# A change to a kernel

A Trainium2 kernel in raw Bass. Each change is traced through the code before it is run; then its result is given, and at the end why.

## The inputs

From the reference program:

~~~python
kernel_name = 'mk_cond_resid_d2_seqx_r4_64bf8c'
~~~

The reference program's inputs, by name, type and shape:

~~~text
x: float32 [16, 256, 512]
cond_2048: float32 [16, 512]
L0_cond_W_emb: float32 [512, 1024]
L0_cond_b_emb: float32 [1024]
L0_cond_g_norm: float32 [512]
L0_cond_W_qkv: float32 [512, 1536]
L0_cond_g_q: float32 [32]
L0_cond_g_k: float32 [32]
L0_cond_W_out: float32 [512, 512]
L1_cond_W_ih: float32 [512, 1536]
L1_cond_W_hh: float32 [512, 1536]
L1_cond_b_ih: float32 [1536]
L1_cond_b_hh: float32 [1536]
~~~

## The kernel

This version passes the check below. Parts that the changes do not touch are left out, as marked.

~~~python
from contextlib import ExitStack
import concourse.bass as bass
from concourse import mybir
F32 = mybir.dt.float32
F32R = mybir.dt.float32r
BF16 = mybir.dt.bfloat16
ALU = mybir.AluOpType
ACT = mybir.ActivationFunctionType
AXX = mybir.AxisListType.X
NB = 16
T = 256
D = 512
NH = 16
DH = 32
KC = 4
ST = 8
NT = T // ST
EPS = 1e-6
ADDR = 16512
class Sem:
    def __init__(self, handle):
        self.h = handle
        self.n = 0
    def up(self, k):
        self.n += k
        return (self, self.n)
class Queues:
    def __init__(self):
        self.q = {}
    def put(self, engine, fn, waits, sem, k):
        tok = sem.up(k) if sem is not None else None
        self.q.setdefault(engine, []).append((list(waits), fn, sem, k))
        return tok
    def emit(self, engine, eng):
        reached = {}
        for waits, fn, sem, k in self.q.get(engine, []):
            for tok in waits:
                if tok is None:
                    continue
# ... lines 40 to 43 left out
            ins = fn(eng)
            if sem is not None:
                ins.then_inc(sem.h, k)
def cond_resid_kernel(nc, x, cond, W_emb, b_emb, g_norm, W_qkv, g_q, g_k, W_out, W_ih, W_hh, b_ih, b_hh, out):
    gscr = nc.dram_tensor("gscr", [NT, 128, 4, 3, 128], F32, kind="Internal").ap()
    xscr = nc.dram_tensor("xscr", [T, NB, D], F32, kind="Internal").ap()
    with ExitStack() as ctx:
        def sem(name):
            return Sem(ctx.enter_context(nc.semaphore(name)))
        Q = Queues()
        def pe(fn, *waits, inc=None):
            return Q.put("pe", fn, waits, inc, 1)
        def dve(fn, *waits, inc=None):
            return Q.put("dve", fn, waits, inc, 1)
        def act(fn, *waits, inc=None):
            return Q.put("act", fn, waits, inc, 1)
        before = [None]
        def pool(fn, *waits, inc):
            before[0] = Q.put("pool", fn, [before[0], *waits], inc, 1)
            return before[0]
        def dma(dst, src, *waits, inc):
            return Q.put("sp", lambda e: e.dma_start(dst, src), waits, inc, 16)
        arena = ctx.enter_context(nc.sbuf_tensor("arena", [128, 207 * 1024 // 4], F32))
        base = [ADDR]
        def sb(name, shape, dt=F32):
            n = 2 if dt == BF16 else 4
            for k in shape[1:]:
                n *= k
            h = nc.alloc_sbuf_tensor_at(name, shape, dt, offset=base[0])
            base[0] += (n + 31) // 32 * 32
            assert base[0] <= ADDR + 207 * 1024, name
            return h[:]
        ident = sb("ident", [128, 128])
        Aff = sb("Aff", [128, KC, NB])
        Shf = sb("Shf", [128, KC, NB])
        condT = sb("condT", [128, KC, NB])
        vT = sb("vT", [128, 14])
        gqs = sb("gqs", [128, 1])
# ... lines 82 to 94 left out
        bsum = sb("bsum", [128, 128], BF16)
        bias = sb("bias", [128, 3 * D])
# ... lines 97 to 99 left out
        a_st = base[0]
        st = [(sb(f"kst{e}", [128, 4, 2, KC, 128], F32R), sb(f"qst{e}", [128, 4, 2, KC, 128], F32R)) for e in range(2)]
        a_kh = base[0]
        kh, kl, qh, ql = (sb(n, [128, 2, KC, 128], F32R) for n in ("kh", "kl", "qh", "ql"))
        a_xf = base[0]
        xf = sb("xf", [128, KC, T])
        a_xh = base[0]
        xh = sb("xh", [128, KC, T], F32R)
        xl = sb("xl", [128, KC, T], F32R)
        a_xb = base[0]
        xb = sb("xb", [128, 2, D])
        raw = sb("raw", [128, 2, D])
        wout = sb("wout", [128, KC, D])
        oT = sb("oT", [128, 2, KC, T])
        xres = sb("xres", [128, 2, D])
        x1s = sb("x1s", [128, 2, D])
        V = sb("V", [128, 2, 2, D])
        sq = sb("sq", [128, 2, D])
        P = sb("P", [128, 2, 4, T])
        PT = sb("PT", [128, 4, 2, 128])
        base[0] = a_st
        wemb = sb("wemb", [128, KC, 2 * D])
        wstage = sb("wstage", [128, KC, 3 * D])
        cnat = sb("cnat", [NB, D])
        vnat = sb("vnat", [14, 128])
        assert base[0] <= a_kh
        base[0] = a_w
        whh = sb("whh", [128, KC, 3 * D])
        wih = sb("wih", [128, KC, 3 * D])
        assert base[0] <= a_st
        GI = sb("GI", [128, 2, ST, 4, 128])
        assert base[0] <= a_st + 2 * 16384
        base[0] = a_kh
        nat = sb("nat", [128, 2, 3 * D])
        x1T = sb("x1T", [128, 2, KC, 128])
        assert base[0] <= a_xf
        x1n = sb("x1n", [128, 2, D])
        assert base[0] <= a_xh
        outG = sb("outG", [128, 2, ST, 128])
        assert base[0] <= a_xb
        hG = sb("hG", [128, 2, 128])
        hT = sb("hT", [128, 128])
        bhn = sb("bhn", [128, 128])
        v_r, v_u, v_v, v_w, v_n, v_z, v_d = (sb(f"v{k}", [128, 128]) for k in range(7))
        assert base[0] <= a_xb + 8192
        bhh = outG.rearrange("p e s f -> p (e s f)")[:, 0:3 * D]
        ps = ctx.enter_context(nc.psum_tensor("ps", [128, 8, 512], F32))
        pS = [ps[:, 2 * e:2 * e + 2, :].rearrange("p a (j t) -> p (a j) t", t=T) for e in range(2)]
        pP = ps[:, 4:6, :].rearrange("p a (j k t) -> p (a j) k t", j=2, k=2)
        pO = [ps[:, 6, 128 * e:128 * e + 128] for e in range(2)]
        pR = [ps[:, 6, 256 + 128 * e:384 + 128 * e] for e in range(2)]
        pM = ps[:, 7, :]
        (s_lc, s_lwe, s_lw, s_lwo, s_x, s_xr, s_id, s_cT, s_cTs, s_ss, s_aff, s_ws, s_wi, s_ssx, s_rx, s_xs, s_xT, s_xn,
         s_xh, s_xlo, s_qkv, s_raw, s_sq, s_red, s_rq, s_nrm, s_qT, s_qTs, s_kTs, s_kst, s_qst, s_v, s_S, s_mx, s_ex, s_ri,
         s_rb, s_P, s_pa, s_pd, s_rT, s_pv, s_o, s_op, s_x1) = (
            sem(n) for n in ("s_lc s_lwe s_lw s_lwo s_x s_xr s_id s_cT s_cTs s_ss s_aff s_ws s_wi s_ssx s_rx s_xs s_xT s_xn "
# ... lines 156 to 158 left out
        xtok = {}
        def x_load(b):
            xtok["x"] = dma(xb, x[b].rearrange("(i p) d -> p i d", p=128), xtok.get("xT"), inc=s_x)
        x_load(0)
        dma(cnat, cond, inc=s_lc)
        dma(vnat[0:8, :], b_emb.rearrange("(c p) -> c p", p=128), inc=s_lc)
        dma(vnat[8:12, :], g_norm.rearrange("(c p) -> c p", p=128), inc=s_lc)
        for j in range(4):
            dma(vnat[12:13, 32 * j:32 * j + 32], g_q.rearrange("(o p) -> o p", o=1), inc=s_lc)
            t_cs = dma(vnat[13:14, 32 * j:32 * j + 32], g_k.rearrange("(o p) -> o p", o=1), inc=s_lc)
        t_we = dma(wemb, W_emb.rearrange("(c p) n -> p c n", p=128), inc=s_lwe)
        t_wl = [dma(wstage[:, :, g * D:(g + 1) * D], W_qkv[:, g * D:(g + 1) * D].rearrange("(c p) n -> p c n", p=128), inc=s)
                for g, s in ((1, s_lw), (0, sem("s_lw0")), (2, sem("s_lw2")))]
        t_wo = dma(wout, W_out.rearrange("(c p) n -> p c n", p=128), inc=s_lwo)
        t_id0 = pool(lambda e: e.memset(ident, 0.0), inc=s_id)
        t_id = pool(lambda e: e.affine_select(out=ident, in_=ident, compare_op=ALU.not_equal, fill=1.0,
                                              base=0, pattern=[[-1, 128]], channel_multiplier=1), t_id0, inc=s_id)
        t_mh = pool(lambda e: e.memset(mh, -0.5), inc=s_id)
        def x_square(b):
            for i in range(2):
                r = sqn[0] % 2
                sqn[0] += 1
                xtok["ssx"] = act(lambda e, i=i, r=r: e.activation(sq[:, r, :], xb[:, i, :], ACT.Square,
                                                                   accum_out=ssx[:, i:i + 1]),
                                  xtok["x"], sqfree.get(r), xtok.get("rx"), inc=s_ssx)
                sqfree[r] = xtok["ssx"]
            t = pool(lambda e: e.tensor_scalar(msx, ssx, 1.0 / D, EPS, ALU.mult, ALU.add),
                     xtok["ssx"], xtok.get("rx"), inc=s_rx)
            xtok["rx"] = pool(lambda e: e.tensor_tensor(rx, msx, mh[:, 0:2], ALU.pow),
                              t, t_mh, xtok.get("xs"), inc=s_rx)
        def x_scale(b):
            for i in range(2):
                xtok["xs"] = dve(lambda e, i=i: e.tensor_scalar(xb[:, i, :], xb[:, i, :], rx[:, i:i + 1], None, ALU.mult),
                                 xtok["rx"], inc=s_xs)
        misc = {"free": []}
        def x_transpose(b, half):
            v = pM.rearrange("p (c t) -> p c t", c=2)
            waits = [xtok["xs"], t_id, *misc["free"]]
            for k in range(2):
                for i in range(2):
                    c = 2 * half + k
                    last = k == 1 and i == 1
                    tok = pe(lambda e, k=k, i=i, c=c: e.transpose(v[:, k, 128 * i:128 * i + 128],
                                                                  xb[:, i, 128 * c:128 * c + 128], ident),
                             *waits, inc=s_xT if last else None)
            if half:
                xtok["xT"] = tok
# ... lines 206 to 217 left out
        sqfree = {}
        rawn = [0]
        rawfree = {}
# ... lines 221 to 223 left out
        stok = {}
        used = {}
        def project(b, i, g):
            waits = [xtok["xn"], t_ws[g], *misc["free"]]
            m = slice(128 * i, 128 * i + 128)
            n = slice(g * D, (g + 1) * D)
            for c in range(KC):
                for k, (xp, wp) in enumerate(((xh, wqh), (xl, wqh), (xh, wql))):
                    tok = pe(lambda e, c=c, k=k, xp=xp, wp=wp: e.matmul(pM, xp[:, c, m], wp[:, c, n],
                                                                        start=(c == 0 and k == 0),
                                                                        stop=(c == KC - 1 and k == 2)),
                             *waits, inc=s_qkv if (c, k) == (KC - 1, 2) else None)
            xtok["qkv"] = tok
            if g == 2:
# ... lines 238 to 257 left out
        def normalize(b, i, g):
            r, t1, t5 = gtok[(b, i, g)]
            rv = raw[:, r, :].rearrange("p (h d) -> p h d", d=DH)
            t6 = dve(lambda e: e.tensor_tensor(rv, rv, rq[:, r, :].unsqueeze(2).to_broadcast([128, NH, DH]), ALU.mult),
                     t1, t5, inc=s_nrm)
            redfree[("n", r)] = t6
            gtok[(b, i, g)] = (r, t6)
        def turn(b, i, g):
            r, t6 = gtok.pop((b, i, g))
            v = pM.rearrange("p (c t) -> p c t", c=KC)
            waits = [t6, t_id, *misc["free"]]
            for c in range(KC):
                tok = pe(lambda e, c=c: e.transpose(v[:, c, :], raw[:, r, 128 * c:128 * c + 128], ident),
                         *waits, inc=s_qT if c == KC - 1 else None)
            rawfree[r] = tok
            if g == 0:
# ... lines 274 to 282 left out
        def stack(b, g):
            for r in range(4):
                src = ((qh, ql)[r // 2], (kh, kl)[r % 2])[g]
                for j in range(4):
                    t = dma(st[b % 2][1 - g][32 * r:32 * r + 32, j].bitcast(F32), src[32 * j:32 * j + 32].bitcast(F32), gtok[("t", g)],
                            used.get(("S", b - 2)), *t_pre, inc=(s_qst, s_kst)[g])
            stok["qk"[g]] = t
            ready.setdefault(b, []).append(t)
        NU = NB * 8
        at = {}
        def unit(U):
            return U // 8, U % 4, (U % 8) // 4
        def a_scores(U):
            b, c, i = unit(U)
            e2 = U % 2
            kst, qst = st[b % 2]
            for j in range(4):
                tok = pe(lambda e, j=j: e.matmul(pS[e2][:, j, :], qst[:, j, i, c, :], kst[:, j, :, c, :],
                                                 start=True, stop=True),
                         *ready[b], at.get(("ex", U - 2)), inc=s_S if j == 3 else None)
            at[("S", U)] = tok
            if U % 8 == 7:
                used[("S", b)] = tok
            at[("mx", U)] = dve(lambda e: e.tensor_reduce(nmx[:, e2, :], pS[e2], AXX, ALU.max, negate=True),
                                tok, at.get(("ex", U - 2)), inc=s_mx)
        def a_exp(U):
            e2 = U % 2
            for j in range(4):
                tok = act(lambda e, j=j: e.activation(P[:, e2, j, :], pS[e2][:, j, :], ACT.Exp, bias=nmx[:, e2, j:j + 1],
                                                      accum_out=rsum[:, e2, j:j + 1]),
                          at[("mx", U)], at.get(("T", U - 2)), at.get(("ri", U - 2)), inc=s_ex if j == 3 else None)
            at[("ex", U)] = tok
            at[("ri", U)] = dve(lambda e: e.reciprocal(rinv[:, e2, :], rsum[:, e2, :]), tok, at.get(("rb", U - 2)), inc=s_ri)
            at[("rb", U)] = dve(lambda e: e.tensor_copy(rB[:, e2, :].rearrange("p (j d) -> p j d", j=4),
                                                        rinv[:, e2, :].unsqueeze(2).to_broadcast([128, 4, DH])),
                                at[("ri", U)], at.get(("rT", U - 2)), inc=s_rb)
        def a_turn(U):
            e2 = U % 2
            for j in range(4):
                for k in range(2):
# ... lines 323 to 330 left out
            at[("pd", U)] = dve(lambda e: e.tensor_copy(PT[:, 2:4, :, :], pP[:, 2:4, :, :]), at[("T", U)],
                                at.get(("pv", U - 1)), inc=s_pd)
            at[("rc", U)] = act(lambda e: e.copy(rTs[:, e2, :], pR[e2]), at[("rT", U)], at.get(("o", U - 2)), inc=s_pa)
        def a_out(U):
            b, c, i = unit(U)
            e2 = U % 2
            for k in range(2):
                for j in range(4):
                    h = 4 * c + j
                    tok = pe(lambda e, j=j, k=k, h=h: e.matmul(pO[e2][32 * j:32 * j + 32, :],
                                                               V[:, b % 2, k, 32 * h:32 * h + 32], PT[:, j, k, :],
                                                               start=(k == 0), stop=(k == 1)),
                             at[("rc", U)], at[("pd", U)], at.get(("o", U - 1)),
                             inc=s_pv if (j, k) == (3, 1) else None)
            at[("pv", U)] = tok
            if U % 8 == 7:
                used[("pv", b)] = tok
            at[("o", U)] = dve(lambda e: e.tensor_tensor(oT[:, b % 2, c, 128 * i:128 * i + 128], pO[e2], rTs[:, e2, :],
                                                         ALU.mult),
                               tok, at[("rc", U)], used.get(("op", b - 2, i)), inc=s_o)
        def r_load(b):
            xtok["r"] = dma(xres, x[b].rearrange("(i p) d -> p i d", p=128), used.get(("x1", b - 1)), inc=s_xr)
        def out_proj(b, i):
            waits = [at[("o", 8 * b + 4 * i + 3)], t_wi, *misc["free"]]
            for c in range(KC):
                tok = pe(lambda e, c=c: e.matmul(pM, oT[:, b % 2, c, 128 * i:128 * i + 128], wout[:, c, :],
                                                 start=(c == 0), stop=(c == KC - 1)),
                         *waits, inc=s_op if c == KC - 1 else None)
            used[("op", b, i)] = tok
            t = dve(lambda e: e.tensor_tensor(x1s[:, i, :], pM, xres[:, i, :], ALU.add), tok, xtok["r"],
                    used.get(("xo", i)), inc=s_x1)
            misc["free"] = [t]
            if i:
                used[("x1", b)] = t
            used[("xo", i)] = dma(xscr[128 * i:128 * i + 128, b, :], x1s[:, i, :], t, inc=s_xo[i])
# ... lines 366 to 424 left out
        def slots(b):
            n, m = b + 1, b + 2
            s = {k: [] for k in range(16)}
            def place(k, f, *a):
                s[k].append(lambda: f(*a))
            if m < NB:
# ... lines 431 to 443 left out
            place(3, r_load, b)
            place(11, out_proj, b, 0)
            if m < NB:
                place(6, x_square, m)
                place(10, x_scale, m)
                place(12, x_transpose, m, 0)
                place(14, x_transpose, m, 1)
            if m == NB:
                place(13, b_load)
            if n == NB:
                place(1, b_clear)
                place(8, b_prepare)
                place(12, first_turn)
                for g in range(3):
                    place(13 + g, first_gate, g)
            return s
        (s_bl, s_bb, s_bz, s_b0, s_bn, s_bias, s_lwh, s_lwi, s_1T, s_1c, s_g, s_gb, s_rn, s_z, s_tr, s_u, s_w, s_n, s_d,
         s_tz, s_h, s_hc, s_og) = (
            sem(n) for n in ("s_bl s_bb s_bz s_b0 s_bn s_bias s_lwh s_lwi s_1T s_1c s_g s_gb s_rn s_z s_tr s_u s_w s_n s_d "
                             "s_tz s_h s_hc s_og").split())
        s_xl, s_st, s_gl, s_out = ([sem(f"{n}{e}") for e in range(2)] for n in ("s_xl", "s_st", "s_gl", "s_out"))
        bt = {}
        t_P = []
        F = [ps[:, 3, :], ps[:, 4, :], ps[:, 5, :]]
        ffree = {}
        gn = [0]
        x_v = xscr.rearrange("(t s) b d -> t (s b) d", s=ST)
        def t_xo(tt):
            i = tt // (NT // 2)
            return (s_xo[i], s_xo[i].n)
        def load_x1(tt):
            bt[("xl", tt)] = dma(x1n[:, tt % 2, :], x_v[tt], t_xo(tt), *bt["E"], bt.get(("1T", tt - 2)), inc=s_xl[tt % 2])
        def f_turn(tt, bank=F[2], free=()):
            v = bank.rearrange("p (c t) -> p c t", c=KC)
            for c in range(KC):
                tok = pe(lambda e, c=c: e.transpose(v[:, c, :], x1n[:, tt % 2, 128 * c:128 * c + 128], ident),
                         bt[("xl", tt)], bt.get(("1c", tt - 1)), *(free or t_P), inc=s_1T if c == KC - 1 else None)
            bt[("1T", tt)] = tok
            bt[("1c", tt)] = act(lambda e: e.copy(x1T[:, tt % 2, :, :], v), tok, bt.get(("gi", tt - 2)), inc=s_1c)
            if 2 <= tt + 2 < NT:
                load_x1(tt + 2)
        def f_gate(tt, g, h, c):
            if (h, c) == (0, 0):
                bt["gb"] = gn[0] % 2
                gn[0] += 1
            k = bt["gb"]
            last = (h, c) == (1, KC - 1)
            n = slice(256 * h, 256 * h + 256)
            tok = pe(lambda e: e.matmul(F[k][:, n], x1T[:, tt % 2, c, :], wih[:, c, g * D + 256 * h:g * D + 256 * h + 256],
                                        start=(c == 0), stop=(c == KC - 1)),
                     bt[("1c", tt)], bt["wi"], *ffree.get(k, t_P), inc=s_g if last else None)
            if last:
                ffree[k] = [store_gate(tt, g, F[k], tok)]
        def store_gate(tt, g, bank, tok):
            t = dve(lambda e: e.tensor_tensor(nat[:, tt % 2, g * D:(g + 1) * D], bank, bias[:, g * D:(g + 1) * D], ALU.add),
                    tok, bt["bias"], bt.get(("st", tt - 2)), inc=s_gb)
            bt[("st", tt)] = dma(gscr[tt, :, :, g, :], nat[:, tt % 2, g * D:(g + 1) * D].rearrange("p (j f) -> p j f", j=4),
                                 t, inc=s_st[tt % 2])
            if g == 2:
                bt[("gi", tt)] = tok
                if ("used", tt - 2) in bt or tt < 2:
                    load_g(tt)
            return t
        def first_turn():
            load_x1(0)
            load_x1(1)
            f_turn(0, pM, misc["free"])
            misc["free"] = [bt[("1c", 0)]]
        def first_gate(g):
            waits = [bt[("1c", 0)], bt["wi"], *misc["free"]]
            for c in range(KC):
                tok = pe(lambda e, c=c: e.matmul(pM, x1T[:, 0, c, :], wih[:, c, g * D:(g + 1) * D],
                                                 start=(c == 0), stop=(c == KC - 1)),
                         *waits, inc=s_g if c == KC - 1 else None)
            misc["free"] = [store_gate(0, g, pM, tok)]
        def load_g(tt):
            v = gscr[tt].rearrange("(s b) j g f -> j b s (g f)", s=ST)
            w = xscr.rearrange("(t s) b (j f) -> t j b s f", s=ST, j=4)
            waits = [bt["gz"], *bt.get(("used", tt - 2), [])]
            for j in range(4):
                dma(GI[32 * j:32 * j + 16, tt % 2, :, 3, :], w[tt, j], t_xo(tt), *waits, inc=s_gl[tt % 2])
            for j in range(4):
                bt[("gl", tt)] = dma(GI[32 * j:32 * j + 16, tt % 2, :, 0:3, :].rearrange("p s g f -> p s (g f)"), v[j],
                                     bt[("st", tt)], *waits, inc=s_gl[tt % 2])
        def b_load():
            t_E = bt["E"] = [stok["k"], stok["q"], xtok["qkv"]]
            dma(bias, b_ih.rearrange("(o n) -> o n", o=1).to_broadcast([128, 3 * D]), inc=s_bl)
            bt["bl"] = dma(bhh, b_hh.rearrange("(o n) -> o n", o=1).to_broadcast([128, 3 * D]), *t_E, inc=s_bl)
            t_bz = pool(lambda e: e.memset(bhn, 0.0), *t_E, inc=s_bz)
            t_hz = pool(lambda e: e.memset(hG, 0.0), inc=s_bz)
            for k in range(3):
                bt["bb"] = dma(bhn[32 * k:32 * k + 4, :], b_hh[2 * D:3 * D].rearrange("(j f) -> j f", j=4), t_bz, inc=s_bb)
            for j in range(4):
                bt["h0"] = dma(hG[32 * j:32 * j + 16, 1, :], cond[:, 128 * j:128 * j + 128], t_hz, inc=s_b0)
            bt["wi"] = dma(wih, W_ih.rearrange("(c p) n -> p c n", p=128), *t_E, inc=s_lwi)
            for j in range(4):
                bt["wh"] = dma(whh[32 * j:32 * j + 32, :, :],
                               W_hh[128 * j:128 * j + 128, :].rearrange("(c f) n -> f c n", c=KC), *t_E, inc=s_lwh)
        def b_clear():
            bt["gz"] = pool(lambda e: e.memset(GI, 0.0), used[("S", NB - 2)], inc=s_bz)
        def b_prepare():
            bt["bias"] = dve(lambda e: e.tensor_tensor(bias[:, 0:2 * D], bias[:, 0:2 * D], bhh[:, 0:2 * D], ALU.add),
                             bt["bl"], inc=s_bias)
            parts = [v_r, v_u, v_v]
            rest = [bhn, v_w, v_n]
            t = bt["bb"]
            for k in range(3):
                pk = parts[k].bitcast(BF16)[:, 0:128]
                t = dve(lambda e, k=k, pk=pk: e.tensor_copy(pk, rest[k]), t, inc=s_bn)
                if k < 2:
                    t = dve(lambda e, k=k, pk=pk: e.tensor_tensor(rest[k + 1], rest[k], pk, ALU.subtract), t, inc=s_bn)
            t = dve(lambda e: e.memset(bsum, 0.0), t, inc=s_bn)
            t2 = dve(lambda e: e.memset(selb, 0.0), t, inc=s_bn)
            for k in range(3):
                pk = parts[k].bitcast(BF16)[:, 0:128]
                q = slice(32 * k, 32 * k + 32)
                dve(lambda e, q=q, pk=pk: e.tensor_copy(bsum[q, :], pk[q, :]), t2, inc=s_bn)
                bt["bn"] = dve(lambda e, q=q, k=k: e.tensor_copy(selb[q, :].rearrange("p (j m) -> p j m", j=4),
                                                                 ident[q, 32 * k:32 * k + 4].unsqueeze(2)
                                                                 .to_broadcast([32, 4, 32])), t2, inc=s_bn)
            bt[("hc", -1, 0)] = bt[("hc", -1, 1)] = dve(lambda e: e.transpose(hT, hG[:, 1, :]), bt["h0"], inc=s_hc)
            bt[("h", -1)] = bt["h0"]
        a_scores(0)
        a_exp(0)
        for U in range(NU):
            b = U // 8
            s = slots(b)
            u = U % 8
            if U + 1 < NU:
                a_scores(U + 1)
            if U:
# ... lines 575 to 577 left out
            a_turn(U)
            if U + 1 < NU:
                a_exp(U + 1)
            for f in s[2 * u + 1]:
                f()
        a_out(NU - 1)
        out_proj(NB - 1, 1)
        t_P[:] = [at[("ex", NU - 1)], at[("pa", NU - 1)], at[("pd", NU - 1)], at[("o", NU - 1)]]
        def inject(t):
            pe(lambda e: e.matmul(ps[:, 0, 0:128], ident, GI[:, (t // ST) % 2, t % ST, 0, :], start=True, stop=False,
                                  skip_group_check=True),
               bt[("gl", t // ST)], bt.get(("v", t - 1)), *(t_P if t == 0 else []))
            pe(lambda e: e.matmul(ps[:, 1, 0:128], ident, GI[:, (t // ST) % 2, t % ST, 1, :], start=True, stop=False,
                                  skip_group_check=True), bt.get(("tz", t - 1)))
            pe(lambda e: e.matmul(ps[:, 0, 128:256], selb, bsum, start=False, stop=False, skip_group_check=True), bt["bn"])
        whg = whh.rearrange("p c (g n) -> p c g n", g=3)
        p_n = ps[:, 0, 128:256]
        def step(t, fill):
            tt, s = t // ST, t % ST
            e2 = tt % 2
            gi = GI[:, e2, s, :, :]
            hp, hn = hG[:, (t + 1) % 2, :], hG[:, t % 2, :]
            for c in range(KC):
                for j in range(4):
                    t_rn = pe(lambda e, c=c, j=j: e.matmul(ps[32 * j:32 * j + 32, 0, 0:256], hT[:, 32 * c:32 * c + 32],
                                                           whg[:, c, 0:3:2, 128 * j:128 * j + 128],
                                                           start=False, stop=(c == KC - 1), skip_group_check=True),
                              bt[("hc", t - 1, c // 2)], bt["wh"], inc=s_rn if (c, j) == (KC - 1, 3) else None)
            for c in range(KC):
                for j in range(4):
                    t_zz = pe(lambda e, c=c, j=j: e.matmul(ps[32 * j:32 * j + 32, 1, 0:128], hT[:, 32 * c:32 * c + 32],
                                                           whg[:, c, 1, 128 * j:128 * j + 128],
                                                           start=False, stop=(c == KC - 1), skip_group_check=True),
                              inc=s_z if (c, j) == (KC - 1, 3) else None)
            bt[("tr", t)] = act(lambda e: e.activation(v_r, ps[:, 0, 0:128], ACT.Tanh, scale=0.5), t_rn, bt.get(("v", t - 1)),
                                inc=s_tr)
            k2 = [slice(64 * k, 64 * k + 64) for k in range(2)]
            tv, tw, tn, td, te, th = ([None] * 2 for _ in range(6))
            for k, q in enumerate(k2):
                tv[k] = dve(lambda e, q=q: e.scalar_tensor_tensor(out=v_v[:, q], in0=v_r[:, q], scalar=1.0, in1=p_n[:, q],
                                                                  op0=ALU.add, op1=ALU.mult), bt[("tr", t)], inc=s_u)
            bt[("v", t)] = tv[1]
            for k, q in enumerate(k2):
                tw[k] = dve(lambda e, q=q: e.scalar_tensor_tensor(out=v_w[:, q], in0=v_v[:, q], scalar=0.5, in1=gi[:, 2, q],
                                                                  op0=ALU.mult, op1=ALU.add), tv[k], bt.get(("n", t - 1)),
                            inc=s_w)
            for k, q in enumerate(k2):
                tn[k] = act(lambda e, q=q: e.activation(v_n[:, q], v_w[:, q], ACT.Tanh), tw[k], bt.get(("h", t - 1)), inc=s_n)
            bt[("n", t)] = tn[1]
            bt[("tz", t)] = act(lambda e: e.activation(v_z, ps[:, 1, 0:128], ACT.Tanh, scale=0.5), t_zz, bt.get(("h", t - 1)),
                                inc=s_tz)
            for k, q in enumerate(k2):
                td[k] = dve(lambda e, q=q: e.tensor_tensor(v_d[:, q], hp[:, q], v_n[:, q], ALU.subtract), tn[k],
                            bt[("h", t - 1)], inc=s_d)
# ... lines 632 to 634 left out
            for k, q in enumerate(k2):
                th[k] = dve(lambda e, q=q: e.scalar_tensor_tensor(out=hn[:, q], in0=v_d[:, q], scalar=0.5, in1=v_n[:, q],
                                                                  op0=ALU.mult, op1=ALU.add), te[k], bt.get(("og", t - 2)),
                            inc=s_h)
            bt[("h", t)] = th[1]
            if t < T - 1:
                for k, q in enumerate(k2):
                    bt[("hc", t, k)] = dve(lambda e, q=q: e.transpose(hT[:, q], hn[:, q]), th[k], t_zz, inc=s_hc)
            for f in fill:
                f()
            bt[("og", t)] = pool(lambda e: e.tensor_tensor(outG[:, e2, s, :], hn, gi[:, 3, :], ALU.add), bt[("h", t)],
                                 bt[("gl", tt)], bt["bias"], bt.get(("out", tt - 2)), inc=s_og)
            if s == ST - 1:
                o_v = out.rearrange("b (t s) (j f) -> t j b s f", s=ST, j=4)
                for j in range(4):
                    bt[("out", tt)] = dma(o_v[tt, j], outG[32 * j:32 * j + 16, e2, :, :], bt[("og", t)], inc=s_out[e2])
                bt[("used", tt)] = [bt[("og", t)], bt[("h", t)]]
                if ("gi", tt + 2) in bt:
                    load_g(tt + 2)
            if t < T - 1:
                inject(t + 1)
        def pieces(tt):
            p = [lambda g=g, h=h, c=c: f_gate(tt, g, h, c) for g in range(3) for h in range(2) for c in range(KC)]
            return [lambda: (f_turn(tt), p[0]())] + p[1:]
# ... lines 659 to 668 left out
        def _(eng):
            Q.emit("sp", eng)
            for z in (*s_out, *s_st, *s_xo):
                eng.wait_ge(z.h, z.n)
        @block.tensor
        def _(eng):
            Q.emit("pe", eng)
        @block.vector
        def _(eng):
            Q.emit("dve", eng)
        @block.scalar
        def _(eng):
            Q.emit("act", eng)
        @block.gpsimd
        def _(eng):
            Q.emit("pool", eng)
_INS = ['x', 'cond_2048', 'L0_cond_W_emb', 'L0_cond_b_emb', 'L0_cond_g_norm', 'L0_cond_W_qkv', 'L0_cond_g_q',
        'L0_cond_g_k', 'L0_cond_W_out', 'L1_cond_W_ih', 'L1_cond_W_hh', 'L1_cond_b_ih', 'L1_cond_b_hh']
_OUTS = [((16, 256, 512), 'float32')]
def kernel(**inputs):
# ... lines 689 to 694 left out
    for name in _INS:
        a = _np.ascontiguousarray(inputs[name])
        arrays[f"in_{name}_dram"] = a
        args.append(nc.dram_tensor(f"in_{name}_dram", a.shape, _mybir.dt.from_np(a.dtype), kind="ExternalInput").ap())
    for i, (shape, dtype) in enumerate(_OUTS):
        dt = _mybir.dt.from_np(_np.dtype(dtype))
        args.append(nc.dram_tensor(f"out_{i}_dram", shape, dt, kind="ExternalOutput").ap())
# ... lines 702 to 706 left out
~~~

## The check

Each version is built for the chip and then run in the instruction-level simulator with its race detector on. The run must end, and the outputs must be finite and agree with the reference within bounds. A version can fail by a data race, a semaphore race, a deadlock, NaN or inf, wrong values, a read of memory that it has not written, or a refusal by the build. The simulator fills memory that was never written with NaN and refuses most reads of bytes that still belong to an earlier tile.

## Change 1, to the kernel above

~~~diff
--- before.py
+++ after.py
@@ -45,7 +45,7 @@
             if sem is not None:
                 ins.then_inc(sem.h, k)
 def cond_resid_kernel(nc, x, cond, W_emb, b_emb, g_norm, W_qkv, g_q, g_k, W_out, W_ih, W_hh, b_ih, b_hh, out):
-    gscr = nc.dram_tensor("gscr", [NT, 128, 4, 3, 128], F32, kind="Internal").ap()
+    gscr = nc.dram_tensor("gscr", [NT, 128, 4, 5, 128], F32, kind="Internal").ap()
     xscr = nc.dram_tensor("xscr", [T, NB, D], F32, kind="Internal").ap()
     with ExitStack() as ctx:
         def sem(name):
@@ -74,6 +74,7 @@
             assert base[0] <= ADDR + 207 * 1024, name
             return h[:]
         ident = sb("ident", [128, 128])
+        identr = sb("identr", [128, 128], F32R)
         Aff = sb("Aff", [128, KC, NB])
         Shf = sb("Shf", [128, KC, NB])
         condT = sb("condT", [128, KC, NB])
@@ -109,12 +110,15 @@
         a_xb = base[0]
         xb = sb("xb", [128, 2, D])
         raw = sb("raw", [128, 2, D])
+        a_wo = base[0]
         wout = sb("wout", [128, KC, D])
         oT = sb("oT", [128, 2, KC, T])
         xres = sb("xres", [128, 2, D])
         x1s = sb("x1s", [128, 2, D])
         V = sb("V", [128, 2, 2, D])
+        a_sq = base[0]
         sq = sb("sq", [128, 2, D])
+        a_P = base[0]
         P = sb("P", [128, 2, 4, T])
         PT = sb("PT", [128, 4, 2, 128])
         base[0] = a_st
@@ -123,26 +127,47 @@
         cnat = sb("cnat", [NB, D])
         vnat = sb("vnat", [14, 128])
         assert base[0] <= a_kh
+        base[0] = a_P
+        bhh = sb("bhh", [128, 3 * D])
+        rest = [sb(f"rest{k}", [128, 128]) for k in range(3)]
+        parts = [sb(f"part{k}", [128, 128], BF16) for k in range(3)]
         base[0] = a_w
         whh = sb("whh", [128, KC, 3 * D])
-        wih = sb("wih", [128, KC, 3 * D])
+        wih_h = sb("wih_h", [128, KC, 3 * D], F32R)
         assert base[0] <= a_st
-        GI = sb("GI", [128, 2, ST, 4, 128])
-        assert base[0] <= a_st + 2 * 16384
+        wst = sb("wst", [128, KC, 3 * D])
+        base[0] = a_st
+        wih_l = sb("wih_l", [128, KC, 3 * D], F32R)
+        x1h, x1l = (sb(n, [128, 2, KC, 128], F32R) for n in ("x1h", "x1l"))
+        a_st1 = a_st + 2 * 16384
+        assert base[0] <= a_st1
+        base[0] = a_st1
+        GI1 = sb("GI1", [128, ST, 6, 128], F32R)
+        outG = sb("outG", [128, 2, ST, 128])
+        assert base[0] <= a_kh
         base[0] = a_kh
-        nat = sb("nat", [128, 2, 3 * D])
-        x1T = sb("x1T", [128, 2, KC, 128])
-        assert base[0] <= a_xf
-        x1n = sb("x1n", [128, 2, D])
-        assert base[0] <= a_xh
-        outG = sb("outG", [128, 2, ST, 128])
-        assert base[0] <= a_xb
+        GI0 = sb("GI0", [128, ST, 6, 128], F32R)
+        a_nat = [base[0], a_wo]
+        nat0 = sb("nat0", [128, 5, D])
+        x1n0 = sb("x1n0", [128, D])
+        assert base[0] <= a_wo
+        base[0] = a_wo
+        nat1 = sb("nat1", [128, 5, D])
+        v_r, v_v, v_w, v_n, v_z, v_d = (sb(f"v{k}", [128, 128]) for k in range(6))
+        assert base[0] <= a_wo + 16384
+        nat = [nat0, nat1]
+        base[0] = a_nat[0]
+        natr0 = sb("natr0", [128, 4, D], F32R)
+        base[0] = a_nat[1]
+        natr1 = sb("natr1", [128, 4, D], F32R)
+        natr = [natr0, natr1]
+        GI = [GI0, GI1]
+        base[0] = a_sq
         hG = sb("hG", [128, 2, 128])
         hT = sb("hT", [128, 128])
-        bhn = sb("bhn", [128, 128])
-        v_r, v_u, v_v, v_w, v_n, v_z, v_d = (sb(f"v{k}", [128, 128]) for k in range(7))
-        assert base[0] <= a_xb + 8192
-        bhh = outG.rearrange("p e s f -> p (e s f)")[:, 0:3 * D]
+        x1n1 = sb("x1n1", [128, D])
+        x1n = [x1n0, x1n1]
+        assert base[0] <= a_P
         ps = ctx.enter_context(nc.psum_tensor("ps", [128, 8, 512], F32))
         pS = [ps[:, 2 * e:2 * e + 2, :].rearrange("p a (j t) -> p (a j) t", t=T) for e in range(2)]
         pP = ps[:, 4:6, :].rearrange("p a (j k t) -> p (a j) k t", j=2, k=2)
@@ -173,6 +198,7 @@
         t_id0 = pool(lambda e: e.memset(ident, 0.0), inc=s_id)
         t_id = pool(lambda e: e.affine_select(out=ident, in_=ident, compare_op=ALU.not_equal, fill=1.0,
                                               base=0, pattern=[[-1, 128]], channel_multiplier=1), t_id0, inc=s_id)
+        t_idr = pool(lambda e: e.tensor_copy(identr, ident), t_id, inc=s_id)
         t_mh = pool(lambda e: e.memset(mh, -0.5), inc=s_id)
         def x_square(b):
             for i in range(2):
@@ -310,7 +336,7 @@
             for j in range(4):
                 tok = act(lambda e, j=j: e.activation(P[:, e2, j, :], pS[e2][:, j, :], ACT.Exp, bias=nmx[:, e2, j:j + 1],
                                                       accum_out=rsum[:, e2, j:j + 1]),
-                          at[("mx", U)], at.get(("T", U - 2)), at.get(("ri", U - 2)), inc=s_ex if j == 3 else None)
+                          at[("mx", U)], at.get(("T", U - 2), bt["bn"]), at.get(("ri", U - 2)), inc=s_ex if j == 3 else None)
             at[("ex", U)] = tok
             at[("ri", U)] = dve(lambda e: e.reciprocal(rinv[:, e2, :], rsum[:, e2, :]), tok, at.get(("rb", U - 2)), inc=s_ri)
             at[("rb", U)] = dve(lambda e: e.tensor_copy(rB[:, e2, :].rearrange("p (j d) -> p j d", j=4),
@@ -451,17 +477,21 @@
             if m == NB:
                 place(13, b_load)
             if n == NB:
-                place(1, b_clear)
-                place(8, b_prepare)
+                place(0, b_weights)
+                place(4, b_first)
+                for g in range(3):
+                    place(5 + 2 * g, b_split, g)
                 place(12, first_turn)
                 for g in range(3):
                     place(13 + g, first_gate, g)
             return s
-        (s_bl, s_bb, s_bz, s_b0, s_bn, s_bias, s_lwh, s_lwi, s_1T, s_1c, s_g, s_gb, s_rn, s_z, s_tr, s_u, s_w, s_n, s_d,
+        (s_bl, s_bb, s_bz, s_b0, s_bn, s_bias, s_lwh, s_1T, s_1c, s_g, s_gb, s_gh, s_gx, s_rn, s_z, s_tr, s_u, s_w, s_n, s_d,
          s_tz, s_h, s_hc, s_og) = (
-            sem(n) for n in ("s_bl s_bb s_bz s_b0 s_bn s_bias s_lwh s_lwi s_1T s_1c s_g s_gb s_rn s_z s_tr s_u s_w s_n s_d "
+            sem(n) for n in ("s_bl s_bb s_bz s_b0 s_bn s_bias s_lwh s_1T s_1c s_g s_gb s_gh s_gx s_rn s_z s_tr s_u s_w s_n s_d "
                              "s_tz s_h s_hc s_og").split())
         s_xl, s_st, s_gl, s_out = ([sem(f"{n}{e}") for e in range(2)] for n in ("s_xl", "s_st", "s_gl", "s_out"))
+        s_lwi = [sem(f"s_lwi{g}") for g in range(3)]
+        s_wsp = sem("s_wsp")
         bt = {}
         t_P = []
         F = [ps[:, 3, :], ps[:, 4, :], ps[:, 5, :]]
@@ -472,14 +502,16 @@
             i = tt // (NT // 2)
             return (s_xo[i], s_xo[i].n)
         def load_x1(tt):
-            bt[("xl", tt)] = dma(x1n[:, tt % 2, :], x_v[tt], t_xo(tt), *bt["E"], bt.get(("1T", tt - 2)), inc=s_xl[tt % 2])
+            bt[("xl", tt)] = dma(x1n[tt % 2], x_v[tt], t_xo(tt), *bt["E"], bt.get(("1T", tt - 2)), inc=s_xl[tt % 2])
         def f_turn(tt, bank=F[2], free=()):
             v = bank.rearrange("p (c t) -> p c t", c=KC)
             for c in range(KC):
-                tok = pe(lambda e, c=c: e.transpose(v[:, c, :], x1n[:, tt % 2, 128 * c:128 * c + 128], ident),
+                tok = pe(lambda e, c=c: e.transpose(v[:, c, :], x1n[tt % 2][:, 128 * c:128 * c + 128], ident),
                          bt[("xl", tt)], bt.get(("1c", tt - 1)), *(free or t_P), inc=s_1T if c == KC - 1 else None)
             bt[("1T", tt)] = tok
-            bt[("1c", tt)] = act(lambda e: e.copy(x1T[:, tt % 2, :, :], v), tok, bt.get(("gi", tt - 2)), inc=s_1c)
+            t = act(lambda e: e.copy(x1h[:, tt % 2, :, :], v), tok, bt["wi"], bt.get(("gi", tt - 2)), inc=s_1c)
+            bt[("1c", tt)] = dve(lambda e: e.tensor_tensor(x1l[:, tt % 2, :, :], v, x1h[:, tt % 2, :, :].bitcast(F32),
+                                                           ALU.subtract), t, bt.get(("gi", tt - 2)), inc=s_1c)
             if 2 <= tt + 2 < NT:
                 load_x1(tt + 2)
         def f_gate(tt, g, h, c):
@@ -489,80 +521,103 @@
             k = bt["gb"]
             last = (h, c) == (1, KC - 1)
             n = slice(256 * h, 256 * h + 256)
-            tok = pe(lambda e: e.matmul(F[k][:, n], x1T[:, tt % 2, c, :], wih[:, c, g * D + 256 * h:g * D + 256 * h + 256],
-                                        start=(c == 0), stop=(c == KC - 1)),
-                     bt[("1c", tt)], bt["wi"], *ffree.get(k, t_P), inc=s_g if last else None)
+            for m, (xp, wp) in enumerate(((x1h, wih_h), (x1l, wih_h), (x1h, wih_l))):
+                tok = pe(lambda e, m=m, xp=xp, wp=wp: e.matmul(F[k][:, n], xp[:, tt % 2, c, :],
+                                                               wp[:, c, g * D + 256 * h:g * D + 256 * h + 256],
+                                                               start=(c == 0 and m == 0), stop=(c == KC - 1 and m == 2)),
+                         bt[("1c", tt)], bt["wl"], *ffree.get(k, t_P), inc=s_g if last and m == 2 else None)
             if last:
                 ffree[k] = [store_gate(tt, g, F[k], tok)]
         def store_gate(tt, g, bank, tok):
-            t = dve(lambda e: e.tensor_tensor(nat[:, tt % 2, g * D:(g + 1) * D], bank, bias[:, g * D:(g + 1) * D], ALU.add),
-                    tok, bt["bias"], bt.get(("st", tt - 2)), inc=s_gb)
-            bt[("st", tt)] = dma(gscr[tt, :, :, g, :], nat[:, tt % 2, g * D:(g + 1) * D].rearrange("p (j f) -> p j f", j=4),
-                                 t, inc=s_st[tt % 2])
+            e2 = tt % 2
+            k = 4 if g == 2 else 2 + g
+            t = t1 = dve(lambda e: e.tensor_tensor(nat[e2][:, k, :], bank, bias[:, g * D:(g + 1) * D], ALU.add),
+                         tok, bt["bias"], bt.get(("st", tt - 2)), inc=s_gb)
+            put = [4]
+            if g < 2:
+                t = act(lambda e: e.copy(natr[e2][:, g, :], nat[e2][:, k, :]), t, bt.get(("st", tt - 2)), inc=s_gh)
+                t = pool(lambda e: e.tensor_tensor(natr[e2][:, k, :], nat[e2][:, k, :], nat[e2][:, g, :], ALU.subtract),
+                         t, inc=s_gx)
+                put = [g, k]
+            for m in put:
+                bt[("st", tt)] = dma(gscr[tt, :, :, m, :], nat[e2][:, m, :].rearrange("p (j f) -> p j f", j=4), t,
+                                     inc=s_st[e2])
             if g == 2:
                 bt[("gi", tt)] = tok
                 if ("used", tt - 2) in bt or tt < 2:
                     load_g(tt)
-            return t
+            return t1
         def first_turn():
             load_x1(0)
             load_x1(1)
             f_turn(0, pM, misc["free"])
             misc["free"] = [bt[("1c", 0)]]
         def first_gate(g):
-            waits = [bt[("1c", 0)], bt["wi"], *misc["free"]]
+            waits = [bt[("1c", 0)], bt["wl"], *misc["free"]]
             for c in range(KC):
-                tok = pe(lambda e, c=c: e.matmul(pM, x1T[:, 0, c, :], wih[:, c, g * D:(g + 1) * D],
-                                                 start=(c == 0), stop=(c == KC - 1)),
-                         *waits, inc=s_g if c == KC - 1 else None)
+                for m, (xp, wp) in enumerate(((x1h, wih_h), (x1l, wih_h), (x1h, wih_l))):
+                    tok = pe(lambda e, c=c, m=m, xp=xp, wp=wp: e.matmul(pM, xp[:, 0, c, :], wp[:, c, g * D:(g + 1) * D],
+                                                                        start=(c == 0 and m == 0),
+                                                                        stop=(c == KC - 1 and m == 2)),
+                             *waits, inc=s_g if (c, m) == (KC - 1, 2) else None)
             misc["free"] = [store_gate(0, g, pM, tok)]
         def load_g(tt):
             v = gscr[tt].rearrange("(s b) j g f -> j b s (g f)", s=ST)
             w = xscr.rearrange("(t s) b (j f) -> t j b s f", s=ST, j=4)
-            waits = [bt["gz"], *bt.get(("used", tt - 2), [])]
+            g = GI[tt % 2].bitcast(F32)
+            waits = [bt[("gz", tt % 2)], *bt.get(("used", tt - 2), [])]
             for j in range(4):
-                dma(GI[32 * j:32 * j + 16, tt % 2, :, 3, :], w[tt, j], t_xo(tt), *waits, inc=s_gl[tt % 2])
+                dma(g[32 * j:32 * j + 16, :, 5, :], w[tt, j], t_xo(tt), *waits, inc=s_gl[tt % 2])
             for j in range(4):
-                bt[("gl", tt)] = dma(GI[32 * j:32 * j + 16, tt % 2, :, 0:3, :].rearrange("p s g f -> p s (g f)"), v[j],
+                bt[("gl", tt)] = dma(g[32 * j:32 * j + 16, :, 0:5, :].rearrange("p s g f -> p s (g f)"), v[j],
                                      bt[("st", tt)], *waits, inc=s_gl[tt % 2])
         def b_load():
-            t_E = bt["E"] = [stok["k"], stok["q"], xtok["qkv"]]
-            dma(bias, b_ih.rearrange("(o n) -> o n", o=1).to_broadcast([128, 3 * D]), inc=s_bl)
-            bt["bl"] = dma(bhh, b_hh.rearrange("(o n) -> o n", o=1).to_broadcast([128, 3 * D]), *t_E, inc=s_bl)
-            t_bz = pool(lambda e: e.memset(bhn, 0.0), *t_E, inc=s_bz)
-            t_hz = pool(lambda e: e.memset(hG, 0.0), inc=s_bz)
-            for k in range(3):
-                bt["bb"] = dma(bhn[32 * k:32 * k + 4, :], b_hh[2 * D:3 * D].rearrange("(j f) -> j f", j=4), t_bz, inc=s_bb)
+            t_E = bt["E"] = [stok["k"], stok["q"], xtok["qkv"], *rawfree.values(), *sqfree.values()]
+            t_hz = pool(lambda e: e.memset(hG, 0.0), *t_E, inc=s_bz)
+            bt[("gz", 0)] = pool(lambda e: e.memset(GI[0].bitcast(F32), 0.0), inc=s_bz)
             for j in range(4):
                 bt["h0"] = dma(hG[32 * j:32 * j + 16, 1, :], cond[:, 128 * j:128 * j + 128], t_hz, inc=s_b0)
-            bt["wi"] = dma(wih, W_ih.rearrange("(c p) n -> p c n", p=128), *t_E, inc=s_lwi)
             for j in range(4):
                 bt["wh"] = dma(whh[32 * j:32 * j + 32, :, :],
                                W_hh[128 * j:128 * j + 128, :].rearrange("(c f) n -> f c n", c=KC), *t_E, inc=s_lwh)
-        def b_clear():
-            bt["gz"] = pool(lambda e: e.memset(GI, 0.0), used[("S", NB - 2)], inc=s_bz)
-        def b_prepare():
+        def b_weights():
+            for g in range(3):
+                n = slice(g * D, (g + 1) * D)
+                bt[("wi", g)] = dma(wst[:, :, n], W_ih[:, n].rearrange("(c p) n -> p c n", p=128), used[("S", NB - 2)],
+                                    inc=s_lwi[g])
+            bt["wi"] = bt[("wi", 2)]
+        def b_split(g):
+            n = slice(g * D, (g + 1) * D)
+            t = act(lambda e: e.copy(wih_h[:, :, n], wst[:, :, n]), bt[("wi", g)], inc=s_wsp)
+            bt["wl"] = dve(lambda e: e.tensor_tensor(wih_l[:, :, n], wst[:, :, n], wih_h[:, :, n].bitcast(F32), ALU.subtract),
+                           t, inc=s_wsp)
+        def b_bias_load():
+            dma(bias, b_ih.rearrange("(o n) -> o n", o=1).to_broadcast([128, 3 * D]), inc=s_bl)
+            bt["bl"] = dma(bhh, b_hh.rearrange("(o n) -> o n", o=1).to_broadcast([128, 3 * D]), inc=s_bl)
+            t_bz = pool(lambda e: e.memset(rest[0], 0.0), inc=s_bz)
+            for k in range(3):
+                bt["bb"] = dma(rest[0][32 * k:32 * k + 4, :], b_hh[2 * D:3 * D].rearrange("(j f) -> j f", j=4), t_bz, inc=s_bb)
+        def b_bias():
             bt["bias"] = dve(lambda e: e.tensor_tensor(bias[:, 0:2 * D], bias[:, 0:2 * D], bhh[:, 0:2 * D], ALU.add),
                              bt["bl"], inc=s_bias)
-            parts = [v_r, v_u, v_v]
-            rest = [bhn, v_w, v_n]
             t = bt["bb"]
             for k in range(3):
-                pk = parts[k].bitcast(BF16)[:, 0:128]
-                t = dve(lambda e, k=k, pk=pk: e.tensor_copy(pk, rest[k]), t, inc=s_bn)
+                t = dve(lambda e, k=k: e.tensor_copy(parts[k], rest[k]), t, inc=s_bn)
                 if k < 2:
-                    t = dve(lambda e, k=k, pk=pk: e.tensor_tensor(rest[k + 1], rest[k], pk, ALU.subtract), t, inc=s_bn)
+                    t = dve(lambda e, k=k: e.tensor_tensor(rest[k + 1], rest[k], parts[k], ALU.subtract), t, inc=s_bn)
             t = dve(lambda e: e.memset(bsum, 0.0), t, inc=s_bn)
             t2 = dve(lambda e: e.memset(selb, 0.0), t, inc=s_bn)
             for k in range(3):
-                pk = parts[k].bitcast(BF16)[:, 0:128]
                 q = slice(32 * k, 32 * k + 32)
-                dve(lambda e, q=q, pk=pk: e.tensor_copy(bsum[q, :], pk[q, :]), t2, inc=s_bn)
+                dve(lambda e, q=q, k=k: e.tensor_copy(bsum[q, :], parts[k][q, :]), t2, inc=s_bn)
                 bt["bn"] = dve(lambda e, q=q, k=k: e.tensor_copy(selb[q, :].rearrange("p (j m) -> p j m", j=4),
                                                                  ident[q, 32 * k:32 * k + 4].unsqueeze(2)
                                                                  .to_broadcast([32, 4, 32])), t2, inc=s_bn)
+        def b_first():
             bt[("hc", -1, 0)] = bt[("hc", -1, 1)] = dve(lambda e: e.transpose(hT, hG[:, 1, :]), bt["h0"], inc=s_hc)
             bt[("h", -1)] = bt["h0"]
+        b_bias_load()
+        b_bias()
         a_scores(0)
         a_exp(0)
         for U in range(NU):
@@ -582,20 +637,24 @@
                 f()
         a_out(NU - 1)
         out_proj(NB - 1, 1)
-        t_P[:] = [at[("ex", NU - 1)], at[("pa", NU - 1)], at[("pd", NU - 1)], at[("o", NU - 1)]]
+        t_P[:] = [at[("ex", NU - 1)], at[("pa", NU - 1)], at[("pd", NU - 1)], at[("o", NU - 1)],
+                  used[("op", NB - 1, 0)], used[("op", NB - 1, 1)], used[("S", NB - 1)], *misc["free"]]
+        bt[("gz", 1)] = pool(lambda e: e.memset(GI[1].bitcast(F32), 0.0), *t_P, inc=s_bz)
         def inject(t):
-            pe(lambda e: e.matmul(ps[:, 0, 0:128], ident, GI[:, (t // ST) % 2, t % ST, 0, :], start=True, stop=False,
-                                  skip_group_check=True),
-               bt[("gl", t // ST)], bt.get(("v", t - 1)), *(t_P if t == 0 else []))
-            pe(lambda e: e.matmul(ps[:, 1, 0:128], ident, GI[:, (t // ST) % 2, t % ST, 1, :], start=True, stop=False,
-                                  skip_group_check=True), bt.get(("tz", t - 1)))
+            for k in range(2):
+                pe(lambda e, k=k: e.matmul(ps[:, 0, 0:128], identr, GI[(t // ST) % 2][:, t % ST, 2 * k, :], start=(k == 0),
+                                           stop=False, skip_group_check=True),
+                   bt[("gl", t // ST)], bt.get(("v", t - 1)), *(t_P if t == 0 else [t_idr]))
             pe(lambda e: e.matmul(ps[:, 0, 128:256], selb, bsum, start=False, stop=False, skip_group_check=True), bt["bn"])
+            for k in range(2):
+                pe(lambda e, k=k: e.matmul(ps[:, 1, 0:128], identr, GI[(t // ST) % 2][:, t % ST, 2 * k + 1, :], start=(k == 0),
+                                           stop=False, skip_group_check=True), bt.get(("tz", t - 1)))
         whg = whh.rearrange("p c (g n) -> p c g n", g=3)
         p_n = ps[:, 0, 128:256]
         def step(t, fill):
             tt, s = t // ST, t % ST
             e2 = tt % 2
-            gi = GI[:, e2, s, :, :]
+            gi = GI[e2].bitcast(F32)[:, s, 4:6, :]
             hp, hn = hG[:, (t + 1) % 2, :], hG[:, t % 2, :]
             for c in range(KC):
                 for j in range(4):
@@ -618,7 +677,7 @@
                                                                   op0=ALU.add, op1=ALU.mult), bt[("tr", t)], inc=s_u)
             bt[("v", t)] = tv[1]
             for k, q in enumerate(k2):
-                tw[k] = dve(lambda e, q=q: e.scalar_tensor_tensor(out=v_w[:, q], in0=v_v[:, q], scalar=0.5, in1=gi[:, 2, q],
+                tw[k] = dve(lambda e, q=q: e.scalar_tensor_tensor(out=v_w[:, q], in0=v_v[:, q], scalar=0.5, in1=gi[:, 0, q],
                                                                   op0=ALU.mult, op1=ALU.add), tv[k], bt.get(("n", t - 1)),
                             inc=s_w)
             for k, q in enumerate(k2):
@@ -642,7 +701,7 @@
                     bt[("hc", t, k)] = dve(lambda e, q=q: e.transpose(hT[:, q], hn[:, q]), th[k], t_zz, inc=s_hc)
             for f in fill:
                 f()
-            bt[("og", t)] = pool(lambda e: e.tensor_tensor(outG[:, e2, s, :], hn, gi[:, 3, :], ALU.add), bt[("h", t)],
+            bt[("og", t)] = pool(lambda e: e.tensor_tensor(outG[:, e2, s, :], hn, gi[:, 1, :], ALU.add), bt[("h", t)],
                                  bt[("gl", tt)], bt["bias"], bt.get(("out", tt - 2)), inc=s_og)
             if s == ST - 1:
                 o_v = out.rearrange("b (t s) (j f) -> t j b s f", s=ST, j=4)
~~~

### Trace

1. Hunks in order.
- `gscr` grows from 3 to 5 slots.
- New `identr` (F32R) and address marks `a_wo`, `a_sq`, `a_P`.
- Layout: `bhh`, `rest`, `parts` over `P`; `wih_h`; `wst` and `wih_l` both at `a_st`; `x1h`, `x1l` after them; `GI1`, `outG` over `st[1]`; `GI0`, `nat0`, `x1n0` from `a_kh`; `nat1` and `v_*` over `wout` and `oT`; `natr` aliases `nat`; `hG`, `hT`, `x1n1` over `sq`.
- Pool copy `t_idr` on `s_id`.
- `a_exp` waits on `bt["bn"]` for U = 0, 1.
- `slots`: `b_weights`, `b_first`, `b_split` placed for b = 15.
- New semaphores `s_gh`, `s_gx`, `s_lwi[g]`, `s_wsp`.
- `f_turn`: ScalarE copy and VectorE subtract, both on `s_1c`.
- `f_gate`, `first_gate`: three F32R matmuls per chunk.
- `store_gate`, `load_g`: hi/lo split, five slots.
- `b_load` reduced; bias preparation moved before attention.
- `t_P` widened; `GI[1]` memset; `inject` and `step` reindexed.

2. Space. From `a_st`: `wih_l` 4·1536·4 = 24576, `x1h` and `x1l` 4096 each, total 32768 = `a_st1`. `GI1` 8·6·128·4 = 24576 plus `outG` 8192 = 32768, ending at `a_kh`. From `a_kh`: 24576 + 10240 + 2048 = 36864, against kh..ql 16384 + xf, xh, xl 12288 + xb, raw 8192 = 36864. `nat1` 10240 + 6·512 = 13312 ≤ 16384, which is `wout` (8192) plus `oT` (8192). `sq` region: 1024 + 512 + 2048 = 3584 ≤ 4096. `P` region: 6144 + 1536 + 768 = 8448, which runs 256 bytes into `PT`. `identr` adds 512 bytes; lines 82 to 94 and 97 to 99 are left out, so the total against 207 KiB cannot be formed.

3. Semaphore count. One removed, six added (`s_gh`, `s_gx`, `s_wsp`, three `s_lwi`); a net growth of five.

4. Early bias block, first instructions on VectorE. `bt["bias"]` waits `bt["bl"]`, which is `s_bl` = 32, covering both DMAs. `rest[0]` is memset on Pool (`s_bz` = 1), three DMAs wait on it, and `bt["bb"]` is `s_bb` = 48. The copy/subtract chain passes `t` along. The last copy reads `ident[q, 32 * k:32 * k + 4]` and waits only `t2`. Does anything order it after `t_id`? The chain leads to `bt["bb"]`, whose DMAs wait `t_bz`. `pool` puts `before[0]` in every wait list, and `t_bz` is queued after `t_id`, so the order holds transitively.

5. Is the `P` region free when the bias DMAs land, with no waits? `wemb` (16384), `wstage` (24576), `cnat`, `vnat` lie below `a_kh`, so nothing printed used `P` before. Later writers: `a_exp` for U = 0, 1 waits `bt["bn"]`, the final `s_bn` count. The `bias` add, which reads `bhh`, is earlier on the same VectorE queue and increments `s_bias`; the Trainium skill, page "PSUM — Partial Sum Buffer", gives that queue as strict FIFO. `PT` is written after the transposes of `P`, hence after the exp. Those reuses are covered by the `bn` wait.

6. `b_load` at b = 14, slot 13. `hG` memset over `sq` waits `sqfree.values()`; `GI[0]` memset over kh..xh follows it through `before`, after `stok["k"]`, `stok["q"]`, `xtok["qkv"]`. The placement of the projections (lines 431 to 443) is left out.

7. `b_weights`: DMAs into `wst` over `st[0]` wait `used[("S", 14)]`, the last reader of `st[0]`. Each has its own `s_lwi[g]`, target 16.

8. `b_split(g)` at slots 5, 7, 9 of b = 15, on `s_wsp`:
- ScalarE copy g=0 waits `s_lwi0` ≥ 16, token 1.
- VectorE subtract g=0 waits `s_wsp` ≥ 1, token 2.
- ScalarE copy g=1 waits `s_lwi1` ≥ 16, token 3; subtract waits ≥ 3, token 4.
- g=2: tokens 5 and 6, and `bt["wl"]` is `s_wsp` ≥ 6.

Two engines increment one semaphore. Can a wait be met by other increments? Wait ≥ 1: only the copy g=0 can come first. Wait ≥ 3 on VectorE: the subtract g=0 precedes it in its queue, and the increments come from copy 0, subtract 0 and copy 1, unless copy 2 fills in, and copy 2 follows copy 1 on ScalarE. The more basic question is whether copy 1's increment is ordered after subtract 0's. Copy 1 carries no wait on `s_wsp`. Between slots 5 and 7 lies a loop trip: with slot index 2u+1, slot 5 is u=2 and slot 7 is u=3. In trip u=3, `a_scores(U+1)` queues a VectorE max after subtract 0, and `a_exp(U+1)` on ScalarE waits for that max, `at[("mx", U + 1)]`, before slot 7. So copy 1 follows VectorE work queued behind subtract 0, and the counts arrive in token order. The subtract writes `wih_l` in place over `wst`, after the copy has read it.

9. Do the copies into `wih_h` overwrite live weights? The projection weights at `a_w` were last read at `xtok["qkv"]`. The copy waits only on `bt[("wi", g)]`, and that DMA is issued on SP after the `whh` DMAs waited `t_E`, so the order carries.

10. `s_1c` with two engines. ScalarE copy token 2tt+1, VectorE subtract 2tt+2. Copy(tt+1) waits its transposes, which wait `bt[("1c", tt)]`, so the increments alternate strictly. Both read the same PSUM bank, serialized by `t`. `x1h` over `st[0]` waits `bt["wi"]`.

11. Writes over `oT` and `wout`. `nat1` covers `wout` and 2048 bytes of `oT`; `v_*` covers `oT` bytes 2048 to 5120. `store_gate(1, ·)` follows `f_gate`, which waits `t_P` for a bank's first use; `t_P` now holds both `op` tokens. `step(0)` follows `inject(0)`, which waits `t_P`. `nat0` (xl, xb, raw) is written in `first_gate(0)`, behind `1c`, `xl`, `bt["E"]` with `rawfree`. `x1n1` waits `bt["E"]` with `sqfree`.

12. `store_gate`, g=0: add into slot 2, ScalarE rounds into slot 0, Pool writes the remainder in place into slot 2; g=1 uses slots 3 and 1; g=2 uses slot 4. Five DMAs per tt on `s_st[e2]`: `bt[("st", 0)]` = 80. Stores for tt+2 are gated by the add waiting `st(tt)`. The g=2 DMA waits only the add, and 80 needs all five DMAs. `inject` reads slots 0, 2 for r and 1, 3 for z, `gi` slots 4 and 5, matching `load_g`.

13. `inject` flags. Bank 0: k=0 `start=True` clears the bits, k=1 adds on columns 0:128, and `selb` overwrites 128:256 with bits clear, as the Trainium skill, page "PSUM — Partial Sum Buffer", describes. At t=0 `t_idr` is not waited directly, but `bt[("gl", 0)]` waits `gz0`, a later Pool token.

14. Operands. `GI` is F32R but written through `.bitcast(F32)` by DMA and memset, as `st` is in `stack`; Pool and ScalarE write F32R into SBUF. The Trainium skill does not say whether a Pool F32R output or an F32-written F32R operand is refused. `load_g(1)` needs `bt[("gz", 1)]`, set before `inject`; lines 659 to 668 are left out.

15. Weighing. No certain fault appears in the printed lines. The riskiest new access is the in-place split on shared `s_wsp`, closed by `a_exp` waiting `at[("mx", U)]` between splits. Next come a build refusal of F32R producers or space, and a race on the aliased regions. The version is expected to pass.

Verdict before the run: it passes the check (chance of passing: 57 in 100).

### Result

The version read memory that it had not written, or went out of bounds.

~~~text
RuntimeError: Attempt to read data for sbuf tensor nat0_114 (id: 72) accessed memory that's potentially conflicting with
  - natr0_123 (line 72, 
~~~

## Trying a fix

The message refuses a read through `nat0` (id 72) of bytes that meet `natr0`; its line 72 belongs to `natr0`, and the rest is cut. Change 1 allocates both handles at `a_nat[0]`. In `store_gate(0, 0)` VectorE writes slot 2 through `nat`, ScalarE writes slot 0 through `natr`, and Pool then reads `nat[e2][:, g, :]`, that same slot 0. Its result goes to slot 2 through `natr`, and both store DMAs read slots 0 and 2 through `nat`. `nat1` and `natr1` repeat the slip. A waiting token orders these accesses but does not change which tensor owns the bytes. The repair needs one allocation per buffer, with the other dtype as a view of it. `GI` and `st` already do this with `.bitcast(F32)`. Mending only the Pool operand would leave the DMAs. `wst` and `wih_l` also overlap, but each column group is read through `wst` before `wih_l` writes it.

~~~diff
--- before.py
+++ after.py
@@ -148,18 +148,13 @@
         base[0] = a_kh
         GI0 = sb("GI0", [128, ST, 6, 128], F32R)
-        a_nat = [base[0], a_wo]
-        nat0 = sb("nat0", [128, 5, D])
+        natr0 = sb("natr0", [128, 5, D], F32R)
         x1n0 = sb("x1n0", [128, D])
         assert base[0] <= a_wo
         base[0] = a_wo
-        nat1 = sb("nat1", [128, 5, D])
+        natr1 = sb("natr1", [128, 5, D], F32R)
         v_r, v_v, v_w, v_n, v_z, v_d = (sb(f"v{k}", [128, 128]) for k in range(6))
         assert base[0] <= a_wo + 16384
-        nat = [nat0, nat1]
-        base[0] = a_nat[0]
-        natr0 = sb("natr0", [128, 4, D], F32R)
-        base[0] = a_nat[1]
-        natr1 = sb("natr1", [128, 4, D], F32R)
         natr = [natr0, natr1]
+        nat = [h.bitcast(F32) for h in natr]
         GI = [GI0, GI1]
         base[0] = a_sq
~~~

Every access to a buffer now belongs to one tensor, so the Pool read and the store DMAs cannot meet a second owner. Each buffer stays at 128·5·512 elements, 10240 bytes per partition, so no address moves, and no semaphore count changes. The views follow the form of `GI[0].bitcast(F32)`. What remains is a fault the first one hid: a race in the later recurrence on the reused areas, or the values. Passing is likelier than not. Chance of passing: 77 in 100.

The patched version passed the check.

The run confirms that each buffer under one allocation, with a view, satisfies the check; the patched version was not run on a chip. The patch only quiets the check: bytes, dtypes and waits stay the same, and no part of the change is given up. "The repair needs one allocation per buffer" is false: by the check's rule, reading each slot through the handle that last wrote it would also do. The order claimed for `wst` and `wih_l` guesses that `wst` starts at `a_st`; `a_w` is left out.

## Why change 1 failed

The deciding rule comes from the message and the check's description, not from a skill page: most reads are refused when their bytes belong to a tensor other than the one named. Before the change, `nat` was one F32 tensor, written by the add and read by the store under the same name.

The code orders add, copy, subtract and store through `s_gb`, `s_gh` and `s_gx`, so a chip would read the intended bytes in both versions (not run).

The trace in hindsight. Step 1 recorded "`natr` aliases `nat`", and step 12 dropped it: "ScalarE rounds into slot 0, Pool writes the remainder in place into slot 2". It followed slot numbers and semaphore counts and treated the two names as one buffer. The question left out was which name each read uses, against the name under which its slot was last written.

Step 15 therefore named the wrong riskiest access, and its "No certain fault appears in the printed lines" is false: the two allocations and the reads through `nat` are printed. The split over `wst` and `wih_l` stands unchanged in the patched version.

The byte sums of step 2 and the semaphore counts of step 3 recount correctly. Step 4 wrongly calls the bias block the first VectorE work: `a_scores(0)` needs `ready[0]`, which `stack` fills after `turn` and the VectorE `normalize`, so that work is likely queued earlier, in lines left out. This slip has no bearing on the failure. Step 5 closes the reuse of `bhh` on VectorE queue order together with the `bn` wait, and the simulator accepted those lines in the patched version.

To carry over. When a change allocates a second tensor over bytes of another, for a different dtype or for any other use, list for every read the name under which those bytes were last written. The simulator refuses most reads under the other name even when semaphores order them.
